# A change to a kernel

A Trainium2 kernel in raw Bass. Each change is traced through the code before it is run; then its result is given, and at the end why.

## The inputs

The reference program's inputs, by name, type and shape:

~~~text
L0_attn_x: float32 [16, 512, 128]
L0_attn_wave_w: float32 [16, 128]
L0_attn_wave_b: float32 [16]
L0_attn_kernel_w: float32 [512, 128]
L0_attn_kernel_b: float32 [512]
L0_attn_out_w: float32 [128, 128]
L0_ffn_w12: float32 [8, 512, 128]
L0_ffn_w3: float32 [8, 128, 256]
L0_ffn_gate_w: float32 [8, 128]
L0_c: float32 [16, 128]
L0_wmod: float32 [128, 768]
~~~

## The kernel

This version passes the check below.

~~~python
import concourse.bass as bass
from concourse import mybir
from contextlib import ExitStack
B, L, C = 16, 512, 128
HEADS, D, TAPS, BINS = 8, 16, 32, 64
P = 128
RES = 8
HP = 64
PAIRS = B // 2
NX = L + RES
NG = NX // 8
KROW = BINS + 4
KALL = HEADS * KROW
KHALF = KALL // 2
NV = NX + 2
DO = D + 1
NJ = L // P
TILES = RES * HEADS
UNIT = 2 ** 19
EXPERTS, FF = 8, 256
HALVES = FF // P
NTOK = 512
RPT = NTOK // P
EPS = 1e-5
MAX_FREQ, MIN_FREQ = 16.0, 1.0
def build(nc, x, wave_wT, wave_b, kern_wT, kern_b, out_wT, w12T, w3T, gateT, cT, wmod,
          c_rel, c_bin, c_tok, c_ident, c_iota, out):
    fp32, i32, u32 = mybir.dt.float32, mybir.dt.int32, mybir.dt.uint32
    ALU, ACT, AX = mybir.AluOpType, mybir.ActivationFunctionType, mybir.AxisListType
    def rows(ap, extra):
        return bass.AP(ap.tensor, ap.offset, [list(ap.ap[0])] + [list(e) for e in extra])
    xflat = x.rearrange("b l c -> (b l c)").rearrange("(i p n) -> p i n", i=PAIRS, p=P)
    oflat = out.rearrange("b l c -> (b l c)").rearrange("(i p n) -> i p n", i=PAIRS, p=P)
    modscr = nc.dram_tensor("mod_scratch", [B, 6 * C], fp32, kind="Internal")
    hscr = nc.dram_tensor("h_scratch", [PAIRS, 2 * L * C], fp32, kind="Internal")
    kscr = nc.dram_tensor("k_scratch", [PAIRS, RES, P * KALL], fp32, kind="Internal")
    ctx = ExitStack()
    with ctx:
        def sb(name, shape, dt=fp32):
            return ctx.enter_context(nc.sbuf_tensor(name, shape, dt))
        def pb(name):
            return ctx.enter_context(nc.psum_tensor(name, [P, 512], fp32))
        def sem(name):
            return ctx.enter_context(nc.semaphore(name))
        rel = sb("rel", [P, NV])
        binpos = sb("binpos", [P, BINS - 1])
        tokpos = sb("tokpos", [P, RES])
        ident = sb("ident", [P, P])
        iota = sb("iota", [P, EXPERTS])
        kw = sb("kw", [P, KALL])
        kbias = sb("kbias", [P, KALL])
        ww = sb("ww", [P, 2 * HEADS])
        wbias = sb("wbias", [P, 2 * HEADS])
        ow = sb("ow", [P, C])
        w12 = sb("w12", [P, EXPERTS * 2 * FF])
        w3 = sb("w3", [P, EXPERTS * HALVES, C])
        gw = sb("gw", [P, EXPERTS])
        ct = sb("ct", [P, B])
        cs = sb("cs", [P, B])
        wm = sb("wm", [P, 6 * C])
        mod = sb("mod", [B, 6 * C])
        msign = sb("msign", [B, C])
        mabs = sb("mabs", [B, C])
        xs = sb("xs", [P, PAIRS, RES * C])
        xc = sb("xc", [P, RES, C])
        mb = sb("mb", [P, 6, C])
        stats = sb("stats", [P, RES, 6])
        mv = sb("mv", [P, RES, 2])
        var = sb("var", [P, RES])
        std = sb("std", [P, RES])
        rstd = sb("rstd", [P, RES])
        rtmp = sb("rtmp", [P, RES])
        hn = sb("hn", [P, RES, C])
        ht = sb("ht", [P, RES, P])
        h2t = sb("h2t", [P, RES, P])
        xo = sb("xo", [P, RES, C])
        gb = sb("gb", [P, C])
        hjr = sb("hjr", [P, 2 * NJ, C])
        hj = sb("hj", [P, 2 * NJ, HEADS * DO])
        hedge = sb("hedge", [P, 2, C])
        wv = sb("wv", [P, RES, 2 * HEADS])
        freq = sb("freq", [P, RES, HEADS])
        shift = sb("shift", [P, RES, HEADS])
        inv = sb("inv", [P, RES, HEADS])
        pscale = sb("pscale", [P, RES, HEADS])
        pbias = sb("pbias", [P, RES, HEADS])
        dcap = sb("dcap", [P, RES, HEADS])
        ufloor = sb("ufloor", [P, RES, HEADS])
        posf = sb("posf", [P, RES, HEADS])
        left = sb("left", [P, RES, HEADS])
        wtot = sb("wtot", [P, RES, HEADS])
        kn = sb("kn", [P, RES, HEADS, KROW])
        kdiff = sb("kdiff", [P, 2, HEADS, BINS - 1])
        vq = sb("vq", [P, HEADS, BINS - 1])
        vq2 = sb("vq2", [P, 2, HEADS, BINS - 1])
        tq = sb("tq", [P, HEADS, BINS - 1], i32)
        tq2 = sb("tq2", [P, HEADS, BINS - 1], i32)
        tk = sb("tk", [P, HEADS, BINS - 1])
        red = sb("red", [P, HEADS])
        ks = sb("ks", [P, 2, KALL])
        vt = sb("vt", [P, 2, NV])
        xt = sb("xt", [P, 2, NV], i32)
        frac = sb("frac", [P, 2, 2, NV], i32)
        up = sb("up", [P, 2, NX])
        down = sb("down", [P, 2, NX])
        aup = sb("aup", [P, 2, NX])
        adown = sb("adown", [P, 2, NX])
        att = sb("att", [P, 2, 512])
        ys = sb("ys", [P, HEADS, DO])
        clip = sb("clip", [P, HEADS])
        clipl = sb("clipl", [P, HEADS])
        clipr = sb("clipr", [P, HEADS])
        ya = sb("ya", [P, C])
        yb = sb("yb", [P, C])
        yy = sb("yy", [P, RES, C])
        sc = sb("sc", [P, RES, EXPERTS])
        top = sb("top", [P, RES, 8])
        topi = sb("topi", [P, RES, 8], u32)
        topf = sb("topf", [P, RES, 8])
        gd = sb("gd", [P, RES])
        ge = sb("ge", [P, RES])
        g1 = sb("g1", [P, RES])
        g2 = sb("g2", [P, RES])
        gden = sb("gden", [P, RES])
        oh1 = sb("oh1", [P, RES, EXPERTS])
        oh2 = sb("oh2", [P, RES, EXPERTS])
        prob = sb("prob", [P, RES, EXPERTS])
        sh = sb("sh", [P, 2, NTOK])
        hid = sb("hid", [P, 2, HALVES, NTOK])
        acc = sb("acc", [P, RES, C])
        cell = sb("cell", [P, 1])
        pcell = sb("pcell", [P, 1])
        ps = [pb(f"ps{n}") for n in range(8)]
        ps_t, ps_k, ps_y, ps_e, ps_f = ps[0:2], ps[2:4], ps[2], ps[3], [ps[4:6], ps[6:8]]
        s_const, s_mod, s_modst, s_modld = sem("consts_loaded"), sem("mod_done"), sem("mod_stored"), sem("mod_loaded")
        s_silu, s_modps = sem("silu_done"), sem("mod_product")
        s_setup = sem("ones_set")
        s_xc, s_var, s_std, s_h = sem("x_copied"), sem("variance"), sem("deviation"), sem("h_ready")
        s_hst, s_hld, s_hj = sem("h_stored"), sem("h_loaded"), sem("hj_ready")
        s_tp, s_tc = sem("transposed"), sem("transposed_copied")
        s_wps, s_wv, s_tanh, s_par = sem("wave_product"), sem("wave_biased"), sem("tanh_done"), sem("params_ready")
        s_kps, s_kn, s_kst = sem("k_product"), sem("k_ready"), [sem(f"k_stored{n}") for n in range(RES)]
        s_vq, s_kdf, s_w = sem("bin_v_ready"), sem("bin_steps_ready"), sem("tap_counts_read")
        s_ksl = [sem(f"ks_loaded{n}") for n in range(2)]
        s_v, s_cl, s_d, s_up, s_down = sem("v_ready"), sem("v_clamped"), sem("fractions_ready"), sem("up_ready"), sem("down_ready")
        s_aup, s_adown = sem("up_weighted"), sem("down_weighted")
        s_at, s_atc, s_y = sem("a_transposed"), sem("a_copied"), sem("y_product")
        s_yu, s_yy = sem("y_read"), sem("y_ready")
        s_op, s_gp, s_gc, s_gd, s_ge = sem("out_product"), sem("gate_product"), sem("gate_used"), sem("gap_ready"), sem("gap_exp")
        s_f, s_si, s_hid, s_e, s_ac = sem("ff_product"), sem("silu_ready"), sem("hidden_ready"), sem("expert_product"), sem("expert_added")
        s_o, s_out, s_ch = sem("out_ready"), sem("out_stored"), sem("dve_step")
        s_end, s_fin = sem("pass_done"), sem("experts_gated")
        AHEAD = 3
        LAST = TILES + 4
        consts = [(rel[:], c_rel), (binpos[:], c_bin), (tokpos[:], c_tok), (ident[:], c_ident), (iota[:], c_iota),
                  (kw[:], kern_wT), (ww[:], wave_wT), (ow[:], out_wT), (gw[:], gateT),
                  (ct[:], cT), (wm[:], wmod), (w12[:], w12T), (w3[:], w3T.rearrange("k p c -> p k c"))]
        for dst, src, n in ((kbias, kern_b, KALL), (wbias, wave_b, 2 * HEADS)):
            consts.append((dst[:], bass.AP(src.tensor, src.offset, [[0, P], [1, n]])))
        NCONST = 16 * (len(consts) + PAIRS)
        NLN = RES + 1
        block = ctx.enter_context(nc.Block())
        @block.sync
        def _(sp):
            for dst, src in consts:
                sp.dma_start(dst, src).then_inc(s_const, 16)
            for i in range(PAIRS):
                sp.dma_start(xs[:, i, :], xflat[:, i, :]).then_inc(s_const, 16)
            sp.wait_ge(s_mod, 2)
            sp.dma_start(modscr[:, :], mod[:, :]).then_inc(s_modst, 16)
            sp.wait_ge(s_modst, 16)
            def snap(v):
                return v if isinstance(v, int) else sp.snap(v)
            def pinned(ap):
                return bass.AP(ap.tensor, snap(ap.offset), [list(e) for e in ap.ap])
            def pair(i):
                row = [modscr[bass.ds(2 * i + b, 1), :] for b in range(2)]
                row = [pinned(bass.AP(a.tensor, a.offset, [[0, HP], [1, 6 * C]])) for a in row]
                hall = hscr[bass.ds(i, 1), :]
                hst = pinned(hall.rearrange("o (p n) -> (o p) n", p=P))
                hin = pinned(hall.rearrange("o (q j c) -> (o j) q c", q=2 * NJ, j=P))
                edges = [(b, e, pinned(bass.AP(hall.tensor, hall.offset + (b * L + tok) * C, [[0, HP], [1, C]])))
                         for b in range(2) for e, tok in ((0, 0), (1, L - 1))]
                sp.wait_ge(s_end, snap(2 * i + 2))
                for b in range(2):
                    sp.dma_start(mb[HP * b:HP * b + HP, :, :].rearrange("p a c -> p (a c)"), row[b]).then_inc(s_modld, 16)
                n_h, n_hst = snap(i + 1), snap(16 * i + 16)
                sp.wait_ge(s_h, n_h)
                sp.dma_start(hst, hn[:, :, :].rearrange("p r c -> p (r c)")).then_inc(s_hst, 16)
                sp.wait_ge(s_hst, n_hst)
                sp.dma_start(hjr[:, :, :], hin).then_inc(s_hld, 16)
                for b, e, src in edges:
                    sp.dma_start(hedge[HP * b:HP * b + HP, e, :], src).then_inc(s_hld, 16)
                n_kst = snap(16 * i + 16)
                def bins_out(r):
                    dst = pinned(kscr[bass.ds(i, 1), r, :].rearrange("o (p n) -> (o p) n", p=P))
                    n_kn = snap(2 * (RES * i + r + 1))
                    sp.wait_ge(s_kn, n_kn)
                    sp.dma_start(dst, kn[:, r, :, :].rearrange("p h k -> p (h k)")).then_inc(s_kst[r], 16)
                def bins_in(r):
                    kr = kscr[bass.ds(i, 1), r, :]
                    src = [pinned(bass.AP(kr.tensor, kr.offset + b * HP * KALL + BINS // 2 + 1, [[KALL - 1, HP], [1, KALL]])) for b in range(2)]
                    if r == 0:
                        sp.wait_ge(s_kst[0], n_kst)
                    if r == 1:
                        for stored in s_kst[1:]:
                            sp.wait_ge(stored, n_kst)
                    if r >= 2:
                        sp.wait_ge(s_adown, snap(TILES * i + HEADS * (r - 1)))
                    for b in range(2):
                        sp.dma_start(ks[HP * b:HP * b + HP, r % 2, :], src[b]).then_inc(s_ksl[r % 2], 16)
                for r in range(RES):
                    bins_out(r)
                    if r == 2:
                        bins_in(0)
                for r in range(1, RES):
                    bins_in(r)
                if not (isinstance(i, int) and i == 0):
                    store(i - 1)
            def store(f):
                dst = pinned(oflat[bass.ds(f, 1), :, :].rearrange("o p n -> (o p) n"))
                sp.wait_ge(s_o, snap(f + 1))
                sp.dma_start(dst, xo[:, :, :].rearrange("p r c -> p (r c)")).then_inc(s_out, 16)
            pair(0)
            with sp.Fori(1, PAIRS) as i:
                pair(i)
            store(PAIRS - 1)
            sp.wait_ge(s_out, 16 * PAIRS)
        @block.gpsimd
        def _(pool):
            c_one = ident[:, 0:1]
            pool.wait_ge(s_const, NCONST)
            for q in range(2 * NJ):
                pool.memset(rows(hj[:, q, D:D + 1], [[DO, HEADS]]), 1.0).then_inc(s_setup, 1)
            pool.wait_ge(s_setup, 2 * NJ)
            def pair(i):
                pool.wait_ge(s_end, 2 * i + 2)
                pool.wait_ge(s_hld, 80 * (i + 1))
                pool.tensor_tensor(pcell[:, :], c_one, c_one, ALU.mult)
                for q in range(2 * NJ):
                    pool.tensor_copy(hj[:, q, :].rearrange("p (h d) -> p h d", d=DO)[:, :, 0:D],
                                     hjr[:, q, :].rearrange("p (h d) -> p h d", d=D)).then_inc(s_hj, 1)
                pool.wait_ge(s_par, i + 1)
                for r in range(RES):
                    if r >= 2:
                        pool.wait_ge(s_w, RES * i + r - 1)
                    if r >= 1:
                        pool.wait_ge(s_vq, 2 * (RES * i + r))
                    pool.tensor_tensor(vq[:, :, :], rows(binpos[:, :], [[0, HEADS], [1, BINS - 1]]),
                                       rows(pscale[:, r, :], [[1, HEADS], [0, BINS - 1]]), ALU.mult).then_inc(s_vq, 1)
                    pool.wait_ge(s_vq, 2 * (RES * i + r) + 1)
                    pool.tensor_tensor(vq2[:, r % 2, :, :], vq[:, :, :],
                                       rows(pbias[:, r, :], [[1, HEADS], [0, BINS - 1]]), ALU.add).then_inc(s_vq, 1)
                    pool.wait_ge(s_kn, 2 * (RES * i + r + 1))
                    pool.tensor_tensor(kdiff[:, r % 2, :, :], kn[:, r, :, 3:2 + BINS],
                                       kn[:, r, :, 2:1 + BINS], ALU.subtract).then_inc(s_kdf, 1)
            pair(0)
            with pool.Fori(1, PAIRS) as i:
                pair(i)
        @block.scalar
        def _(act):
            act.wait_ge(s_const, NCONST)
            act.activation(cs[:, :], ct[:, :], ACT.Silu).then_inc(s_silu, 1)
            act.wait_ge(s_modps, 2)
            for n in range(2):
                act.activation(mod[:, n * 384:n * 384 + 384], ps[n][0:B, 0:384], ACT.Copy).then_inc(s_silu, 1)
            def gated(f, t):
                u = (t - 1) // 2
                if t % 2 == 1 and u < 2 * EXPERTS * HALVES:
                    act.wait_ge(s_f, 32 * f + u + 1)
                    if u >= 2:
                        act.wait_ge(s_hid, 32 * f + u - 1)
                    act.activation(sh[:, u % 2, :], ps_f[u % 2][0][:, :], ACT.Silu).then_inc(s_si, 1)
            def pair(i, experts):
                act.wait_ge(s_end, 2 * i + 2)
                act.activation(xc[:, :, :].rearrange("p r c -> p (r c)"), xs[:, bass.ds(i, 1), :].rearrange("p o n -> p (o n)"),
                               ACT.Copy).then_inc(s_xc, 1)
                act.wait_ge(s_var, 2 * i + 1)
                act.activation(std[:, :], var[:, :], ACT.Sqrt).then_inc(s_std, 1)
                for n in range(2):
                    act.wait_ge(s_tp, 6 * i + n + 1)
                    act.activation(ht[:, 4 * n:4 * n + 4, :].rearrange("p r t -> p (r t)"), ps_t[n][:, :], ACT.Copy).then_inc(s_tc, 1)
                act.wait_ge(s_wv, i + 1)
                act.activation(freq[:, :, :], rows(wv[:, 0, 0:1], [[2, TILES]]), ACT.Tanh, scale=0.5).then_inc(s_tanh, 1)
                act.activation(shift[:, :, :], rows(wv[:, 0, 1:2], [[2, TILES]]), ACT.Tanh).then_inc(s_tanh, 1)
                act.wait_ge(s_par, i + 1)
                def scaled(t):
                    r, h = t // HEADS, t % HEADS
                    if t >= 2:
                        act.wait_ge(s_cl, 2 * (TILES * i + t - 1))
                    act.activation(vt[:, t % 2, :], rel[:, :], ACT.Identity, bias=pbias[:, r, h:h + 1],
                                   scale=pscale[:, r, h:h + 1]).then_inc(s_v, 1)
                def copied(t):
                    act.wait_ge(s_at, TILES * i + t + 1)
                    if t >= 2:
                        act.wait_ge(s_y, TILES * i + t - 1)
                    act.activation(att[:, t % 2, :], ps_t[t % 2][:, :], ACT.Copy).then_inc(s_atc, 1)
                scaled(0)
                scaled(1)
                for t in range(TILES):
                    r, h = t // HEADS, t % HEADS
                    act.wait_ge(s_d, TILES * i + t + 1)
                    if t >= 2:
                        act.wait_ge(s_aup, TILES * i + t - 1)
                    act.activation(up[:, t % 2, :], frac[:, t % 2, 0, 0:NX], ACT.Relu, bias=ufloor[:, r, h:h + 1]).then_inc(s_up, 1)
                    if t >= 2:
                        act.wait_ge(s_adown, TILES * i + t - 1)
                    act.activation(down[:, t % 2, :], frac[:, t % 2, 1, 1:NX + 1], ACT.Relu, bias=dcap[:, r, h:h + 1], scale=-1.0).then_inc(s_down, 1)
                    if t + 2 < TILES:
                        scaled(t + 2)
                    if t >= 1:
                        copied(t - 1)
                    if experts:
                        gated(i - 1, t)
                copied(TILES - 1)
                for n in range(2):
                    act.wait_ge(s_tp, 6 * i + 2 + n + 1)
                    act.activation(ht[:, 4 * n:4 * n + 4, :].rearrange("p r t -> p (r t)"), ps_t[n][:, :], ACT.Copy).then_inc(s_tc, 1)
                act.wait_ge(s_var, 2 * i + 2)
                act.activation(std[:, :], var[:, :], ACT.Sqrt).then_inc(s_std, 1)
                for n in range(2):
                    act.wait_ge(s_tp, 6 * i + 4 + n + 1)
                    act.activation(h2t[:, 4 * n:4 * n + 4, :].rearrange("p r t -> p (r t)"), ps_t[n][:, :], ACT.Copy).then_inc(s_tc, 1)
                act.wait_ge(s_gd, i + 1)
                act.activation(ge[:, :], gd[:, :], ACT.Exp).then_inc(s_ge, 1)
            pair(0, False)
            with act.Fori(1, PAIRS) as i:
                pair(i, True)
            for t in range(LAST):
                gated(PAIRS - 1, t)
        @block.tensor
        def _(pe):
            pe.wait_ge(s_silu, 1)
            for n in range(2):
                nc.tensor.matmul(ps[n][0:B, 0:384], cs[:, :], wm[:, n * 384:n * 384 + 384], start=True, stop=True).then_inc(s_modps, 1)
            pe.wait_ge(s_silu, 3)
            def pair(i, experts):
                def turned(src, n):
                    for r in range(4):
                        last = nc.tensor.transpose(ps_t[n][:, r * P:r * P + P], src[:, 4 * n + r, :], ident[:, :])
                    last.then_inc(s_tp, 1)
                pe.wait_ge(s_h, i + 1)
                for n in range(2):
                    turned(hn, n)
                pe.wait_ge(s_tc, 6 * i + 2)
                for r in range(RES):
                    last = nc.tensor.matmul(ps_f[1][1][:, r * 16:r * 16 + 16], ht[:, r, :], ww[:, :], start=True, stop=True)
                last.then_inc(s_wps, 1)
                for c in range(2 * RES):
                    cols = slice(KHALF * (c % 2), KHALF * (c % 2) + KHALF)
                    if c >= 2:
                        pe.wait_ge(s_kn, 2 * RES * i + c - 1)
                    nc.tensor.matmul(ps_k[c % 2][:, 0:KHALF], ht[:, c // 2, :], kw[:, cols], start=True, stop=True).then_inc(s_kps, 1)
                pe.wait_ge(s_kn, 2 * RES * (i + 1))
                pe.wait_ge(s_hj, 2 * NJ * (i + 1))
                def weigh(t):
                    r, h = t // HEADS, t % HEADS
                    pe.wait_ge(s_atc, TILES * i + t + 1)
                    if h == 0 and r >= 1:
                        pe.wait_ge(s_yu, RES * i + r)
                    for b in range(2):
                        for j in range(NJ):
                            last = nc.tensor.matmul(ps_y[HP * b:HP * b + HP, h * DO:h * DO + DO],
                                                    att[:, t % 2, j * P + HP * b:j * P + HP * b + HP],
                                                    hj[:, b * NJ + j, h * DO:h * DO + DO], start=(j == 0), stop=(j == NJ - 1))
                    last.then_inc(s_y, 1)
                for t in range(TILES):
                    r = t // HEADS
                    pe.wait_ge(s_aup, TILES * i + t + 1)
                    pe.wait_ge(s_adown, TILES * i + t + 1)
                    if t >= 2:
                        pe.wait_ge(s_atc, TILES * i + t - 1)
                    for j in range(NJ):
                        o = RES - r + j * P
                        dst = ps_t[t % 2][:, j * P:j * P + P]
                        nc.tensor.matmul(dst, aup[:, t % 2, o:o + P], ident[:, :], is_transpose=True, start=True, stop=False)
                        last = nc.tensor.matmul(dst, adown[:, t % 2, o - 1:o - 1 + P], ident[:, :], is_transpose=True, start=False, stop=True)
                    last.then_inc(s_at, 1)
                    if t >= 1:
                        weigh(t - 1)
                    if experts:
                        experts_step(i - 1, t)
                weigh(TILES - 1)
                if experts:
                    for t in range(TILES, LAST):
                        experts_step(i - 1, t)
                pe.wait_ge(s_yy, RES * (i + 1))
                for n in range(2):
                    turned(yy, n)
                pe.wait_ge(s_tc, 6 * i + 4)
                for r in range(RES):
                    last = nc.tensor.matmul(ps_k[r // 4][:, (r % 4) * C:(r % 4) * C + C], ht[:, r, :], ow[:, :], start=True, stop=True)
                last.then_inc(s_op, 1)
                pe.wait_ge(s_gc, i + 1)
                for n in range(2):
                    turned(hn, n)
                pe.wait_ge(s_tc, 6 * i + 6)
                for r in range(RES):
                    last = nc.tensor.matmul(ps_t[0][:, r * 8:r * 8 + 8], h2t[:, r, :], gw[:, :], start=True, stop=True)
                last.then_inc(s_gp, 1)
            def experts_step(f, t):
                u, v = t // 2, (t - 5) // 4
                if t % 2 == 0 and u < 2 * EXPERTS * HALVES:
                    q, e, k = u // 16, u // 2 % EXPERTS, u % 2
                    if u >= 2:
                        pe.wait_ge(s_hid, 32 * f + u - 1)
                    for part in range(2):
                        o = e * 2 * FF + part * FF + k * P
                        last = nc.tensor.matmul(ps_f[u % 2][part][:, :], w12[:, o:o + P],
                                                h2t[:, RPT * q:RPT * q + RPT, :].rearrange("p r t -> p (r t)"), start=True, stop=True)
                    last.then_inc(s_f, 1)
                if t % 4 == 1 and 0 <= v < 2 * EXPERTS:
                    e = v % EXPERTS
                    pe.wait_ge(s_hid, 32 * f + 2 * v + 2)
                    if v >= 1:
                        pe.wait_ge(s_ac, 64 * f + RPT * v)
                    for m in range(RPT):
                        for k in range(HALVES):
                            last = nc.tensor.matmul(ps_e[:, m * C:m * C + C], hid[:, v % 2, k, m * P:m * P + P],
                                                    w3[:, e * HALVES + k, :], start=(k == 0), stop=(k == HALVES - 1))
                    last.then_inc(s_e, 1)
            pair(0, False)
            with pe.Fori(1, PAIRS) as i:
                pair(i, True)
            for t in range(LAST):
                experts_step(PAIRS - 1, t)
        CHAIN = chain_len()
        @block.vector
        def _(dve):
            n = [0]
            base = [0]
            def link(ins):
                n[0] += 1
                ins.then_inc(s_ch, 1)
                dve.wait_ge(s_ch, base[0] + n[0])
            def fence():
                nc.vector.memset(cell[:, :], 0.0)
            dve.wait_ge(s_silu, 3)
            for a in (1, 4):
                link(nc.vector.tensor_scalar(mod[:, a * C:a * C + C], mod[:, a * C:a * C + C], 1.0, None, ALU.add))
            for a in (2, 5):
                g = mod[:, a * C:a * C + C]
                nc.vector.tensor_scalar(msign[:, :], g, 0.0, 2.0, ALU.is_ge, ALU.mult)
                link(nc.vector.scalar_tensor_tensor(mabs[:, :], g, -1.0, g, ALU.mult, ALU.max))
                link(nc.vector.tensor_scalar(mabs[:, :], mabs[:, :], 0.25, None, ALU.max))
                link(nc.vector.tensor_scalar(msign[:, :], msign[:, :], -1.0, None, ALU.add))
                nc.vector.tensor_tensor(g, msign[:, :], mabs[:, :], ALU.mult).then_inc(s_mod, 1)
                dve.wait_ge(s_mod, 1 if a == 2 else 2)
            setup = n[0]
            nc.vector.memset(cell[:, :], 0.0).then_inc(s_end, 2)
            def experts_step(f, t):
                u, v = (t - 2) // 2, (t - 7) // 4
                if t % 2 == 0 and 0 <= u < 2 * EXPERTS * HALVES:
                    dve.wait_ge(s_si, 32 * f + u + 1)
                    if u >= 4:
                        dve.wait_ge(s_e, 16 * f + u // 2 - 1)
                    nc.vector.tensor_tensor(hid[:, u // 2 % 2, u % 2, :], sh[:, u % 2, :], ps_f[u % 2][1][:, :], ALU.mult).then_inc(s_hid, 1)
                if t % 4 == 3 and 0 <= v < 2 * EXPERTS:
                    q, e = v // EXPERTS, v % EXPERTS
                    dve.wait_ge(s_e, 16 * f + v + 1)
                    if e:
                        dve.wait_ge(s_ac, 64 * f + RPT * v)
                    for m in range(RPT):
                        r = q * RPT + m
                        o = ps_e[:, m * C:m * C + C]
                        if e == 0:
                            nc.vector.tensor_scalar(acc[:, r, :], o, prob[:, r, 0:1], None, ALU.mult).then_inc(s_ac, 1)
                        else:
                            nc.vector.scalar_tensor_tensor(acc[:, r, :], o, prob[:, r, e:e + 1], acc[:, r, :], ALU.mult, ALU.add).then_inc(s_ac, 1)
            def finished(f):
                dve.wait_ge(s_ac, 64 * f + 64)
                nc.vector.tensor_tensor(acc[:, :, :], acc[:, :, :], rows(gb[:, :], [[0, RES], [1, C]]), ALU.mult).then_inc(s_fin, 1)
                dve.wait_ge(s_fin, f + 1)
                nc.vector.tensor_tensor(xo[:, :, :], xo[:, :, :], acc[:, :, :], ALU.add).then_inc(s_o, 1)
            def pair(i, experts):
                n[0] = 0
                base[0] = CHAIN * i + setup
                T0 = TILES * i
                def normed(which, src, scale, bias, done):
                    for r in range(RES):
                        ins = nc.vector.bn_stats(stats[:, r, :], src[:, r, :])
                    link(ins)
                    fence()
                    for r in range(RES):
                        ins = nc.vector.bn_aggr(mv[:, r, :], stats[:, r, :])
                    link(ins)
                    nc.vector.tensor_scalar(var[:, :], rows(mv[:, 0, 1:2], [[2, RES]]), EPS, None, ALU.add).then_inc(s_var, 1)
                    dve.wait_ge(s_std, 2 * i + which + 1)
                    link(nc.vector.reciprocal(rstd[:, :], std[:, :]))
                    link(nc.vector.tensor_tensor(rtmp[:, :], rstd[:, :], rstd[:, :], ALU.mult))
                    link(nc.vector.tensor_tensor(rtmp[:, :], rtmp[:, :], var[:, :], ALU.mult))
                    link(nc.vector.tensor_scalar(rtmp[:, :], rtmp[:, :], -0.5, 1.5, ALU.mult, ALU.add))
                    link(nc.vector.tensor_tensor(rstd[:, :], rstd[:, :], rtmp[:, :], ALU.mult))
                    for r in range(RES):
                        ins = nc.vector.tensor_scalar(hn[:, r, :], src[:, r, :], mv[:, r, 0:1], rstd[:, r:r + 1], ALU.subtract, ALU.mult)
                    link(ins)
                    link(nc.vector.tensor_tensor(hn[:, :, :], hn[:, :, :], rows(mb[:, scale, :], [[0, RES], [1, C]]), ALU.mult))
                    nc.vector.tensor_tensor(hn[:, :, :], hn[:, :, :], rows(mb[:, bias, :], [[0, RES], [1, C]]), ALU.add).then_inc(done, 1)
                dve.wait_ge(s_xc, i + 1)
                dve.wait_ge(s_modld, 32 * (i + 1))
                normed(0, xc, 1, 0, s_h)
                dve.wait_ge(s_wps, i + 1)
                nc.vector.tensor_tensor(wv[:, :, :], ps_f[1][1][:, 0:RES * 16].rearrange("p (r w) -> p r w", w=16),
                                        rows(wbias[:, :], [[0, RES], [1, 2 * HEADS]]), ALU.add).then_inc(s_wv, 1)
                dve.wait_ge(s_tanh, 2 * (i + 1))
                half = (MAX_FREQ - MIN_FREQ) / 2
                link(nc.vector.tensor_scalar(freq[:, :, :], freq[:, :, :], half, MIN_FREQ + half, ALU.mult, ALU.add))
                link(nc.vector.reciprocal(inv[:, :, :], freq[:, :, :]))
                nc.vector.tensor_tensor(left[:, :, :], freq[:, :, :], shift[:, :, :], ALU.mult)
                link(nc.vector.tensor_scalar(pscale[:, :, :], inv[:, :, :], float(UNIT), None, ALU.mult))
                nc.vector.tensor_scalar(pbias[:, :, :], shift[:, :, :], -float(UNIT), 15.5 * UNIT - 1, ALU.mult, ALU.add)
                nc.vector.tensor_scalar(dcap[:, :, :], pscale[:, :, :], -1.0, None, ALU.add)
                link(nc.vector.tensor_scalar(posf[:, :, :], freq[:, :, :], 1.0 / UNIT, None, ALU.mult))
                nc.vector.tensor_scalar(ufloor[:, :, :], pscale[:, :, :], -float(UNIT - 1), 0.0, ALU.add, ALU.min)
                link(nc.vector.tensor_tensor(left[:, :, :], left[:, :, :], rows(tokpos[:, :], [[1, RES], [0, HEADS]]), ALU.add))
                nc.vector.tensor_scalar(left[:, :, :], left[:, :, :], L / 2.0, None, ALU.is_lt).then_inc(s_par, 1)
                def total(r):
                    dve.wait_ge(s_vq, 2 * (RES * i + r + 1))
                    link(nc.vector.tensor_scalar(tq[:, :, :], vq2[:, r % 2, :, :], -1.0, float(TAPS * UNIT - 1), ALU.max, ALU.min))
                    link(nc.vector.tensor_scalar(tq2[:, :, :], tq[:, :, :], 19, None, ALU.arith_shift_right))
                    dve.wait_ge(s_kdf, RES * i + r + 1)
                    link(nc.vector.scalar_tensor_tensor(tk[:, :, :], tq2[:, :, :], 1.0, kdiff[:, r % 2, :, :], ALU.add, ALU.mult))
                    link(nc.vector.reduce_sum(red[:, :], tk[:, :, :], AX.X))
                    nc.vector.scalar_tensor_tensor(wtot[:, r, :], rows(kn[:, r, 0, 1 + BINS:2 + BINS], [[KROW, HEADS]]), float(TAPS), red[:, :],
                                                   ALU.mult, ALU.subtract).then_inc(s_w, 1)
                def clamped(t):
                    dve.wait_ge(s_v, T0 + t + 1)
                    if t >= 1:
                        dve.wait_ge(s_d, T0 + t)
                    nc.vector.tensor_scalar(xt[:, 0, :], vt[:, t % 2, :], -float(UNIT), float((TAPS - 1) * UNIT), ALU.max, ALU.min).then_inc(s_cl, 1)
                    nc.vector.tensor_scalar(xt[:, 1, :], vt[:, t % 2, :], -1.0, float(TAPS * UNIT - 1), ALU.max, ALU.min).then_inc(s_cl, 1)
                def fractions(t):
                    dve.wait_ge(s_cl, 2 * (T0 + t + 1))
                    if t >= 2:
                        dve.wait_ge(s_up, T0 + t - 1)
                        dve.wait_ge(s_down, T0 + t - 1)
                    nc.vector.tensor_scalar(frac[:, t % 2, :, :], xt[:, :, :], UNIT - 1, None, ALU.bitwise_and).then_inc(s_d, 1)
                def weighted(t, part, out_, ready, done):
                    r, h = t // HEADS, t % HEADS
                    dve.wait_ge(ready, T0 + t + 1)
                    if t >= 2:
                        dve.wait_ge(s_at, T0 + t - 1)
                    ins = nc.vector.tensor_tensor(out_[:, t % 2, :].rearrange("p (g k) -> p g k", k=8), part[:, t % 2, :].rearrange("p (g k) -> p g k", k=8),
                                                  rows(ks[:, r % 2, h * KROW:h * KROW + 1], [[1, NG], [0, 8]]), ALU.mult)
                    ins.then_inc(done, 1)
                def combined(r):
                    dve.wait_ge(s_y, T0 + HEADS * (r + 1))
                    if r == 0:
                        dve.wait_ge(s_hld, 80 * (i + 1))
                    dve.wait_ge(s_w, RES * i + r + 1)
                    nc.vector.tensor_tensor(ys[:, :, :], ps_y[:, 0:HEADS * DO].rearrange("p (h d) -> p h d", d=DO),
                                            rows(posf[:, r, :], [[1, HEADS], [0, DO]]), ALU.mult).then_inc(s_yu, 1)
                    dve.wait_ge(s_yu, RES * i + r + 1)
                    link(nc.vector.tensor_tensor(clip[:, :], wtot[:, r, :], rows(ys[:, 0, D:D + 1], [[DO, HEADS]]), ALU.subtract))
                    link(nc.vector.tensor_tensor(clipl[:, :], clip[:, :], left[:, r, :], ALU.mult))
                    link(nc.vector.tensor_tensor(clipr[:, :], clip[:, :], clipl[:, :], ALU.subtract))
                    v = [a[:, :].rearrange("p (h d) -> p h d", d=D) for a in (ya, yb)]
                    nc.vector.tensor_tensor(v[0], hedge[:, 0, :].rearrange("p (h d) -> p h d", d=D), rows(clipl[:, :], [[1, HEADS], [0, D]]), ALU.mult)
                    link(nc.vector.tensor_tensor(v[1], hedge[:, 1, :].rearrange("p (h d) -> p h d", d=D), rows(clipr[:, :], [[1, HEADS], [0, D]]), ALU.mult))
                    link(nc.vector.tensor_tensor(ya[:, :], ya[:, :], yb[:, :], ALU.add))
                    nc.vector.tensor_tensor(yy[:, r, :].rearrange("p (h d) -> p h d", d=D), v[0], ys[:, :, 0:D], ALU.add).then_inc(s_yy, 1)
                for c in range(2 * RES):
                    dve.wait_ge(s_kps, 2 * RES * i + c + 1)
                    nc.vector.tensor_tensor(rows(kn[:, c // 2, HEADS // 2 * (c % 2), 0:1], [[1, KHALF]]), ps_k[c % 2][:, 0:KHALF],
                                            kbias[:, KHALF * (c % 2):KHALF * (c % 2) + KHALF], ALU.add).then_inc(s_kn, 1)
                    if c in (7, 11, 15):
                        total((c - 7) // 4)
                clamped(0)
                fractions(0)
                for t in range(TILES):
                    r, h = t // HEADS, t % HEADS
                    if t + 1 < TILES:
                        clamped(t + 1)
                    if h == 0:
                        dve.wait_ge(s_ksl[r % 2], 32 * (RES // 2 * i + r // 2 + 1))
                    weighted(t, up, aup, s_up, s_aup)
                    if t + 1 < TILES:
                        fractions(t + 1)
                    weighted(t, down, adown, s_down, s_adown)
                    if h == 1 and r >= 1:
                        combined(r - 1)
                    if h == 4 and r + AHEAD < RES:
                        total(r + AHEAD)
                    if experts:
                        experts_step(i - 1, t)
                if experts:
                    for t in range(TILES, LAST):
                        experts_step(i - 1, t)
                    finished(i - 1)
                    dve.wait_ge(s_out, 16 * i)
                combined(RES - 1)
                dve.wait_ge(s_op, i + 1)
                for m in range(2):
                    o = ps_k[m][:, :].rearrange("p (r c) -> p r c", c=C)
                    link(nc.vector.tensor_tensor(hn[:, 4 * m:4 * m + 4, :], o, rows(mb[:, 2, :], [[0, 4], [1, C]]), ALU.mult))
                link(nc.vector.tensor_tensor(xo[:, :, :], xc[:, :, :], hn[:, :, :], ALU.add))
                normed(1, xo, 4, 3, s_gc)
                dve.wait_ge(s_gp, i + 1)
                link(nc.vector.tensor_copy(sc[:, :, :], ps_t[0][:, 0:RES * 8].rearrange("p (r e) -> p r e", e=8)))
                fence()
                for r in range(RES):
                    ins = nc.vector.max(top[:, r, :], sc[:, r, :])
                link(ins)
                fence()
                for r in range(RES):
                    ins = nc.vector.max_index(topi[:, r, :], top[:, r, :], sc[:, r, :])
                link(ins)
                nc.vector.tensor_tensor(gd[:, :], rows(top[:, 0, 1:2], [[8, RES]]), rows(top[:, 0, 0:1], [[8, RES]]), ALU.subtract).then_inc(s_gd, 1)
                link(nc.vector.tensor_copy(topf[:, :, :], topi[:, :, :]))
                it = rows(iota[:, :], [[0, RES], [1, EXPERTS]])
                nc.vector.tensor_tensor(oh1[:, :, :], it, rows(topf[:, 0, 0:1], [[8, RES], [0, EXPERTS]]), ALU.is_equal)
                nc.vector.tensor_tensor(oh2[:, :, :], it, rows(topf[:, 0, 1:2], [[8, RES], [0, EXPERTS]]), ALU.is_equal)
                dve.wait_ge(s_ge, i + 1)
                link(nc.vector.tensor_scalar(gden[:, :], ge[:, :], 1.0, None, ALU.add))
                link(nc.vector.reciprocal(g1[:, :], gden[:, :]))
                link(nc.vector.tensor_tensor(g2[:, :], g1[:, :], ge[:, :], ALU.mult))
                nc.vector.tensor_tensor(oh1[:, :, :], oh1[:, :, :], rows(g1[:, :], [[1, RES], [0, EXPERTS]]), ALU.mult)
                link(nc.vector.tensor_tensor(oh2[:, :, :], oh2[:, :, :], rows(g2[:, :], [[1, RES], [0, EXPERTS]]), ALU.mult))
                link(nc.vector.tensor_tensor(prob[:, :, :], oh1[:, :, :], oh2[:, :, :], ALU.add))
                nc.vector.tensor_copy(gb[:, :], mb[:, 5, :]).then_inc(s_end, 2)
                assert n[0] == CHAIN, n[0]
            pair(0, False)
            with dve.Fori(1, PAIRS) as i:
                pair(i, True)
            for t in range(LAST):
                experts_step(PAIRS - 1, t)
            finished(PAIRS - 1)
def chain_len():
    norm = 2 + 5 + 2
    params = 5
    bins = RES * 4
    tiles = 0
    combine = RES * 5
    tail = 3
    gate = 3 + 1 + 3 + 2
    return 2 * norm + params + bins + tiles + combine + tail + gate
def kernel(**inputs):
    import numpy as np
    import concourse.bacc as bacc
    from concourse.bass_utils import run_bass_kernel_spmd as run
    f = np.float32
    g = {k: np.asarray(v) for k, v in inputs.items()}
    p = np.arange(P)
    tok = 8 * (p % HP)
    cols = (BINS * np.arange(HEADS)[:, None] + np.clip(np.arange(KROW) - 2, 0, BINS - 1)[None, :]).reshape(-1)
    arrays = {
        "x": g["L0_attn_x"],
        "wave_wT": g["L0_attn_wave_w"].T, "wave_b": g["L0_attn_wave_b"],
        "kern_wT": g["L0_attn_kernel_w"].T[:, cols], "kern_b": g["L0_attn_kernel_b"][cols],
        "out_wT": g["L0_attn_out_w"].T,
        "w12T": g["L0_ffn_w12"].reshape(EXPERTS * 2 * FF, C).T,
        "w3T": g["L0_ffn_w3"].transpose(0, 2, 1).reshape(EXPERTS * HALVES, P, C),
        "gateT": g["L0_ffn_gate_w"].T, "cT": g["L0_c"].T, "wmod": g["L0_wmod"],
        "c_rel": (np.arange(NV)[None, :] - 8 - tok[:, None]).astype(f),
        "c_bin": np.broadcast_to(8 * np.arange(1, BINS) - L // 2, (P, BINS - 1)).astype(f),
        "c_tok": (tok[:, None] + np.arange(RES)[None, :]).astype(f),
        "c_ident": np.eye(P, dtype=f),
        "c_iota": np.broadcast_to(np.arange(EXPERTS), (P, EXPERTS)).astype(f),
    }
    nc = bacc.Bacc("TRN2", target_bir_lowering=False, num_devices=1)
    data, args = {}, []
    for name, a in arrays.items():
        a = np.ascontiguousarray(a)
        data[f"in_{name}"] = a
        args.append(nc.dram_tensor(f"in_{name}", a.shape, mybir.dt.from_np(a.dtype), kind="ExternalInput").ap())
    args.append(nc.dram_tensor("out_0", (B, L, C), mybir.dt.float32, kind="ExternalOutput").ap())
    build(nc, *args)
    r = run(nc, [data], core_ids=[0])
    return r.results[0]["out_0"]
~~~

## The check

Each version is built for the chip and then run in the instruction-level simulator with its race detector on. The run must end, and the outputs must be finite and agree with the reference within bounds. A version can fail by a data race, a semaphore race, a deadlock, NaN or inf, wrong values, a read of memory that it has not written, or a refusal by the build. The simulator fills memory that was never written with NaN and refuses most reads of bytes that still belong to an earlier tile.

## Change 1, to the kernel above

~~~diff
--- before.py
+++ after.py
@@ -17,6 +17,7 @@
 NJ = L // P
 TILES = RES * HEADS
 UNIT = 2 ** 19
+RING = 3
 EXPERTS, FF = 8, 256
 HALVES = FF // P
 NTOK = 512
@@ -57,7 +58,6 @@
         gw = sb("gw", [P, EXPERTS])
         ct = sb("ct", [P, B])
         cs = sb("cs", [P, B])
-        wm = sb("wm", [P, 6 * C])
         mod = sb("mod", [B, 6 * C])
         msign = sb("msign", [B, C])
         mabs = sb("mabs", [B, C])
@@ -103,8 +103,8 @@
         frac = sb("frac", [P, 2, 2, NV], i32)
         up = sb("up", [P, 2, NX])
         down = sb("down", [P, 2, NX])
-        aup = sb("aup", [P, 2, NX])
-        adown = sb("adown", [P, 2, NX])
+        aup = sb("aup", [P, RING, NX])
+        adown = sb("adown", [P, RING, NX])
         att = sb("att", [P, 2, 512])
         ys = sb("ys", [P, HEADS, DO])
         clip = sb("clip", [P, HEADS])
@@ -128,6 +128,7 @@
         sh = sb("sh", [P, 2, NTOK])
         hid = sb("hid", [P, 2, HALVES, NTOK])
         acc = sb("acc", [P, RES, C])
+        wm = acc[:, 0:6, :].rearrange("p a c -> p (a c)")
         cell = sb("cell", [P, 1])
         pcell = sb("pcell", [P, 1])
         ps = [pb(f"ps{n}") for n in range(8)]
@@ -151,10 +152,10 @@
         s_o, s_out, s_ch = sem("out_ready"), sem("out_stored"), sem("dve_step")
         s_end, s_fin = sem("pass_done"), sem("experts_gated")
         AHEAD = 3
-        LAST = TILES + 4
+        LAST = TILES + 5
         consts = [(rel[:], c_rel), (binpos[:], c_bin), (tokpos[:], c_tok), (ident[:], c_ident), (iota[:], c_iota),
                   (kw[:], kern_wT), (ww[:], wave_wT), (ow[:], out_wT), (gw[:], gateT),
-                  (ct[:], cT), (wm[:], wmod), (w12[:], w12T), (w3[:], w3T.rearrange("k p c -> p k c"))]
+                  (ct[:], cT), (wm, wmod), (w12[:], w12T), (w3[:], w3T.rearrange("k p c -> p k c"))]
         for dst, src, n in ((kbias, kern_b, KALL), (wbias, wave_b, 2 * HEADS)):
             consts.append((dst[:], bass.AP(src.tensor, src.offset, [[0, P], [1, n]])))
         NCONST = 16 * (len(consts) + PAIRS)
@@ -265,9 +266,9 @@
             for n in range(2):
                 act.activation(mod[:, n * 384:n * 384 + 384], ps[n][0:B, 0:384], ACT.Copy).then_inc(s_silu, 1)
             def gated(f, t):
-                u = (t - 1) // 2
-                if t % 2 == 1 and u < 2 * EXPERTS * HALVES:
-                    act.wait_ge(s_f, 32 * f + u + 1)
+                u = (t - 2) // 2
+                if t % 2 == 0 and 0 <= u < 2 * EXPERTS * HALVES:
+                    act.wait_ge(s_f, 64 * f + 2 * u + 1)
                     if u >= 2:
                         act.wait_ge(s_hid, 32 * f + u - 1)
                     act.activation(sh[:, u % 2, :], ps_f[u % 2][0][:, :], ACT.Silu).then_inc(s_si, 1)
@@ -308,10 +309,11 @@
                     act.activation(down[:, t % 2, :], frac[:, t % 2, 1, 1:NX + 1], ACT.Relu, bias=dcap[:, r, h:h + 1], scale=-1.0).then_inc(s_down, 1)
                     if t + 2 < TILES:
                         scaled(t + 2)
-                    if t >= 1:
-                        copied(t - 1)
+                    if t >= 2:
+                        copied(t - 2)
                     if experts:
                         gated(i - 1, t)
+                copied(TILES - 2)
                 copied(TILES - 1)
                 for n in range(2):
                     act.wait_ge(s_tp, 6 * i + 2 + n + 1)
@@ -373,13 +375,14 @@
                     for j in range(NJ):
                         o = RES - r + j * P
                         dst = ps_t[t % 2][:, j * P:j * P + P]
-                        nc.tensor.matmul(dst, aup[:, t % 2, o:o + P], ident[:, :], is_transpose=True, start=True, stop=False)
-                        last = nc.tensor.matmul(dst, adown[:, t % 2, o - 1:o - 1 + P], ident[:, :], is_transpose=True, start=False, stop=True)
+                        nc.tensor.matmul(dst, aup[:, t % RING, o:o + P], ident[:, :], is_transpose=True, start=True, stop=False)
+                        last = nc.tensor.matmul(dst, adown[:, t % RING, o - 1:o - 1 + P], ident[:, :], is_transpose=True, start=False, stop=True)
                     last.then_inc(s_at, 1)
-                    if t >= 1:
-                        weigh(t - 1)
+                    if t >= 2:
+                        weigh(t - 2)
                     if experts:
                         experts_step(i - 1, t)
+                weigh(TILES - 2)
                 weigh(TILES - 1)
                 if experts:
                     for t in range(TILES, LAST):
@@ -399,26 +402,26 @@
                     last = nc.tensor.matmul(ps_t[0][:, r * 8:r * 8 + 8], h2t[:, r, :], gw[:, :], start=True, stop=True)
                 last.then_inc(s_gp, 1)
             def experts_step(f, t):
-                u, v = t // 2, (t - 5) // 4
-                if t % 2 == 0 and u < 2 * EXPERTS * HALVES:
+                u, part, v, g = t // 2, t % 2, (t - 6) // 4, (t - 6) % 4
+                if u < 2 * EXPERTS * HALVES:
                     q, e, k = u // 16, u // 2 % EXPERTS, u % 2
-                    if u >= 2:
+                    if u >= 2 and part == 0:
                         pe.wait_ge(s_hid, 32 * f + u - 1)
-                    for part in range(2):
-                        o = e * 2 * FF + part * FF + k * P
-                        last = nc.tensor.matmul(ps_f[u % 2][part][:, :], w12[:, o:o + P],
-                                                h2t[:, RPT * q:RPT * q + RPT, :].rearrange("p r t -> p (r t)"), start=True, stop=True)
-                    last.then_inc(s_f, 1)
-                if t % 4 == 1 and 0 <= v < 2 * EXPERTS:
+                    o = e * 2 * FF + part * FF + k * P
+                    nc.tensor.matmul(ps_f[u % 2][part][:, :], w12[:, o:o + P],
+                                     h2t[:, RPT * q:RPT * q + RPT, :].rearrange("p r t -> p (r t)"), start=True, stop=True).then_inc(s_f, 1)
+                if g < 2 and 0 <= v < 2 * EXPERTS:
                     e = v % EXPERTS
-                    pe.wait_ge(s_hid, 32 * f + 2 * v + 2)
-                    if v >= 1:
-                        pe.wait_ge(s_ac, 64 * f + RPT * v)
-                    for m in range(RPT):
+                    if g == 0:
+                        pe.wait_ge(s_hid, 32 * f + 2 * v + 2)
+                        if v >= 1:
+                            pe.wait_ge(s_ac, 64 * f + RPT * v)
+                    for m in (2 * g, 2 * g + 1):
                         for k in range(HALVES):
                             last = nc.tensor.matmul(ps_e[:, m * C:m * C + C], hid[:, v % 2, k, m * P:m * P + P],
                                                     w3[:, e * HALVES + k, :], start=(k == 0), stop=(k == HALVES - 1))
-                    last.then_inc(s_e, 1)
+                    if g == 1:
+                        last.then_inc(s_e, 1)
             pair(0, False)
             with pe.Fori(1, PAIRS) as i:
                 pair(i, True)
@@ -449,13 +452,14 @@
             setup = n[0]
             nc.vector.memset(cell[:, :], 0.0).then_inc(s_end, 2)
             def experts_step(f, t):
-                u, v = (t - 2) // 2, (t - 7) // 4
-                if t % 2 == 0 and 0 <= u < 2 * EXPERTS * HALVES:
+                u, v = (t - 3) // 2, (t - 8) // 4
+                if t % 2 == 1 and 0 <= u < 2 * EXPERTS * HALVES:
                     dve.wait_ge(s_si, 32 * f + u + 1)
+                    dve.wait_ge(s_f, 64 * f + 2 * u + 2)
                     if u >= 4:
                         dve.wait_ge(s_e, 16 * f + u // 2 - 1)
                     nc.vector.tensor_tensor(hid[:, u // 2 % 2, u % 2, :], sh[:, u % 2, :], ps_f[u % 2][1][:, :], ALU.mult).then_inc(s_hid, 1)
-                if t % 4 == 3 and 0 <= v < 2 * EXPERTS:
+                if t % 4 == 0 and 0 <= v < 2 * EXPERTS:
                     q, e = v // EXPERTS, v % EXPERTS
                     dve.wait_ge(s_e, 16 * f + v + 1)
                     if e:
@@ -538,9 +542,9 @@
                 def weighted(t, part, out_, ready, done):
                     r, h = t // HEADS, t % HEADS
                     dve.wait_ge(ready, T0 + t + 1)
-                    if t >= 2:
-                        dve.wait_ge(s_at, T0 + t - 1)
-                    ins = nc.vector.tensor_tensor(out_[:, t % 2, :].rearrange("p (g k) -> p g k", k=8), part[:, t % 2, :].rearrange("p (g k) -> p g k", k=8),
+                    if t >= RING:
+                        dve.wait_ge(s_at, T0 + t - RING + 1)
+                    ins = nc.vector.tensor_tensor(out_[:, t % RING, :].rearrange("p (g k) -> p g k", k=8), part[:, t % 2, :].rearrange("p (g k) -> p g k", k=8),
                                                   rows(ks[:, r % 2, h * KROW:h * KROW + 1], [[1, NG], [0, 8]]), ALU.mult)
                     ins.then_inc(done, 1)
                 def combined(r):
@@ -577,7 +581,7 @@
                     if t + 1 < TILES:
                         fractions(t + 1)
                     weighted(t, down, adown, s_down, s_adown)
-                    if h == 1 and r >= 1:
+                    if h == 2 and r >= 1:
                         combined(r - 1)
                     if h == 4 and r + AHEAD < RES:
                         total(r + AHEAD)
~~~

### Trace

1. The hunks in order.
- `RING = 3` is a new constant.
- The buffer `wm` is removed and becomes a view of `acc[:, 0:6, :]`, 768 fp32 per partition.
- `aup` and `adown` go from 2 to 3 slots.
- `LAST` becomes TILES + 5 = 69.
- In consts, `wm[:]` becomes `wm`.
- ACT `gated` moves to even t with u=(t-2)//2 and waits s_f at 64f+2u+1.
- ACT `copied` lags by 2.
- PE transposes read slot t%3 and `weigh` lags by 2.
- PE `experts_step` spreads each u over two t and each v over two t, so s_f rises 64 per pass.
- DVE `experts_step` is shifted by one and gains an s_f wait.
- `weighted` uses the ring of 3 and waits s_at at T0+t-2.
- `combined(r-1)` moves to h == 2.

2. Space. `aup` and `adown` each grow by 520·4 = 2080 bytes, 4160 together; `wm` frees 3072, so the net is +1088. The total must be near the limit to matter. Large items in bytes: kw 2176, kbias 2176, w12 16384, w3 8192, mod 3072, xs 32768, xc 4096, mb 3072, hn, ht, h2t, xo 16384, hjr 4096, hj 8·136·4 = 4352, kn 17408, kdiff 4032, vq 2016, vq2 4032, tq, tq2, tk 6048, ks 4352, vt 4176, xt 4176, frac 8352, up and down 8320, aup and adown 12480, att 4096, yy 4096, sh 4096, hid 8192, acc 4096, rel 2088. These come to about 200000 bytes, and the small ones add about 10 to 11 KB: ident 512, ow 512, cs/ct 128, msign/mabs 1024, gb 512, ya/yb 1024, hedge 1024, ys 544, wv 512, ten arrays of 256, top and sc group about 2 KB. This is near the limit of about 208 KiB, so an exact sum follows.

3. Exact sum, running total: rel 2088; binpos 252 → 2340; tokpos 32 → 2372; ident 512 → 2884; iota 32 → 2916; kw, kbias 4352 → 7268; ww, wbias 128 → 7396; ow 512 → 7908; w12 16384 → 24292; w3 8192 → 32484; gw 32 → 32516; ct, cs 128 → 32644; mod 3072 → 35716; msign, mabs 1024 → 36740; xs 32768 → 69508; xc 4096 → 73604; mb 3072 → 76676; stats 192, mv 64, var/std/rstd/rtmp 128 → 77060; hn, ht, h2t, xo 16384 → 93444; gb 512 → 93956; hjr 4096 → 98052; hj 4352 → 102404; hedge 1024 → 103428; wv 512 → 103940; ten [8,8] arrays 2560 → 106500; kn 17408 → 123908; kdiff 4032 → 127940; vq 2016 → 129956; vq2 4032 → 133988; tq, tq2, tk 6048 → 140036; red 32 → 140068; ks 4352 → 144420; vt, xt 8352 → 152772 (522·2·4 = 4176 each); frac 8352 → 161124; up, down 8320 → 169444; aup, adown 12480 → 181924; att 4096 → 186020; ys 544 → 186564; clips 96 → 186660; ya, yb 1024 → 187684; yy 4096 → 191780; sc, top, topi, topf 1024 → 192804; gd to gden 160 → 192964; oh1, oh2, prob 768 → 193732; sh 4096 → 197828; hid 8192 → 206020; acc 4096 → 210116; cells 8 → 210124. Against about 212,800 this leaves about 2,700 bytes. Padding of small tiles to 32 bytes adds little: about 24 for each of rel, vt, xt, frac, 28 for the cells, 4 and 16 for others. It fits.

4. `wm` as an alias. The constant DMA writes acc[:,0:6,:]; PE reads it in the modulation matmuls after `s_silu` 1, which ACT raises after `s_const` NCONST. Does the first `acc` write follow? DVE waits `s_silu` 3 at the start, and ACT reaches that after `s_modps` 2, which the matmuls raise on completion. The first `acc` write is in pass 1. Ordered. `wm[:, n*384:...]` slices an AP; "p a c -> p (a c)" is contiguous, and the DMA destination `wm` is an AP of [128,768]. Legal. Every `acc[:, r, :]` is written at e==0 before it is read.

5. PE expert counts. u=t//2 is below 32 for t<64, so there are 64 s_f increments per f. ACT at u waits 64f+2u+1, the part 0 product. DVE waits 64f+2u+2, part 1. PE matmuls complete in program order, so the counts are monotone. For u>=2, part 0 waits `s_hid` 32f+u-1, meaning hid u-2 finished: this frees both ps_f[u%2] banks, since the DVE product of u-2 read bank [1] and had waited on s_si for the read of bank [0]. Part 1 follows in PE order. For u=0,1 in a new f, the previous f's products finished before `finished`, and `s_fin` and s_end follow. Pass i's wave product in ps_f[1][1] is read by DVE before s_wv; PE reaches experts only after s_aup, which DVE raises later. Closed.

6. h2t lifetime. It is rewritten in the tail of pass i after PE `turned`, whose experts come earlier in PE order and whose s_tp increment completes after those matmuls. Closed.

7. `gated` in ACT. t even, u=(t-2)//2: t=2 gives u=0, t=62 gives u=30, t=64 gives u=31. The loop `for t in range(TILES)` in `pair` runs to t=63 only. For u=31, `gated(i-1, 64)` is needed. Before, t=63 gave u=31 within TILES, so no loop beyond TILES was needed. The new code shows no such loop in ACT `pair`: after the t loop come `copied(TILES - 2)`, `copied(TILES - 1)`, then waits on s_tp. So within passes 1 to 7 the Silu of u=31 is never issued, and s_si gains only 31.

8. Consequence. In pass i=1, DVE in `for t in range(TILES, LAST)` runs t=65: u=(65-3)//2=31 and waits `s_si` ≥ 32·0+31+1 = 32. ACT has raised s_si 31 times and then waits s_tp 6·1+3 = 9. Does PE raise that independently of DVE? PE after weigh(63) runs t=64..68: v=(66-6)//4=15 at t=66 waits `s_hid` 2·15+2 = 32; s_hid is at 31. PE blocks there. So `turned(yy)` is not reached, ACT is held at s_tp 9, and DVE at s_si 32. The cycle is closed: no other engine raises s_si.

9. Could the hang come earlier? Stepping t in pass 1: PE at t issues transposes(t), weigh(t-2), part of u. ACT at t issues copied(t-2), needing s_at of t-2. weigh(t-2) needs s_atc t-1, that is copied(t-2), issued at ACT's step t after up/down of t, which need s_d t+1. DVE clamps t+1 and fractions t+1 need s_up of t-1. All are earlier steps. PE at even t with u=t/2 waits hid u-2, issued by DVE at 2(u-2)+3 = t-1; that needs gated u-2 at ACT t-2, which follows copied(t-4). Fine.

10. `combined(r-1)` at h==2, t=8r+2, waits s_y 8r, that is weigh(8r-1) at PE step 8r+1, which needs s_aup and s_adown of 8r+1, issued earlier by DVE. weigh(8r) at PE step 8r+2 waits s_yu for combined(r-1); that PE step needs aup(8r+2), which DVE issues before combined. Fine. ks slot r%2 is released on s_adown, unaffected.

11. Ring slots. weighted t overwrites slot t%3 after s_at T0+t-2, the transpose of t-3. For t<3 in a new pass, combined(7) of the preceding pass waited s_y 64, behind all transposes. copied(t-2) writing att waits s_y of its t-2 predecessor. Bank ps_t[t%2] is rewritten after s_atc t-1, the copy of t-2, issued at ACT's step t. Fine.

12. ps_e: v=0 at t=6,7 writes all four columns groups; v≥1 waits s_ac for v-1, issued by DVE at t=4v+4 against PE's t=4v+6. DVE's hid write at u≥4 waits s_e u//2-1: u=4 at t=11 needs e of v=0, issued at PE t=7. Fine. The last v=15 on DVE is t=68, inside LAST 69.

13. Weighing. The first pass (i=0, experts False) runs clean. In the loop's first pass, three engines stop for ever: ACT lacks `gated(i-1, 64)`, PE holds at s_hid 32, DVE at s_si 32. This holds on every schedule, and no race or wrong value precedes it. The simulator should report a deadlock in pass 1.

Verdict before the run: it deadlocks (chance of passing: 3 in 100).

### Result

The version deadlocked.

~~~text
DeadlockException: Deadlock detected!
simulate(): machine quiescent with 6 timeline(s) still parked — deadlock:
  Core 0: DVE waits for ACT, ACT waits for PE, PE waits for DVE.
  The program has branches, so an instruction said to be still to come may never run.
  Core 0: DVE is stuck at I-9477 (RegisterAlu, just before kernel.py:461): silu_ready (Sem153) is 31 and must be >= 32. ACT I-1341 (Activation, kernel.py:274) adds 1 on each pass of its loop, and ACT is stuck in that loop at I-2405; 62 more instructions would add to it.
  Core 0: ACT is stuck at I-2405 (Activation, kernel.py:320): transposed (Sem114) is 8 and must be >= 9. PE I-3906 (Matmult, kernel.py:342) adds 1 on each pass of its loop, and PE is stuck in that loop at I-5762; 5 more instructions would add to it.
  Core 0: PE is stuck at I-5762 (RegisterAlu, just before kernel.py:421): hidden_ready (Sem154) is 31 and must be >= 32. DVE I-7728 (TensorTensor, kernel.py:461) adds 1 on each pass of its loop, and DVE is stuck in that loop at I-9477; 63 more instructions would add to it.
  Core 0: PL is stuck at I-9938 (FusedRegOps, just before kernel.py:240): pass_done (Sem160) is 4 and must be >= 6. DVE I-9654 (TensorCopy, kernel.py:624) would add 2, but comes 113 instructions after I-9477, where DVE is stuck.
  Core 0: SP is stuck at I-9936 (FusedRegOps, just before kernel.py:224): out_ready (Sem157) is 0 and must be >= 1. DVE I-9492 (TensorTensor, kernel.py:478) would add 1, but comes 10 instructions after I-9477, where DVE is stuck; 1 more instruction would add to it.
~~~

## Trying a fix

Steps 7 and 8 found it: `silu_ready` 31 of 32 (DVE), `transposed` 8 of 9 (ACT), `hidden_ready` 31 of 32 (PE). The shifted `gated` puts u=31 at t=64, so ACT's `pair` needs the drain loop past TILES that PE and DVE have.

~~~diff
--- before.py
+++ after.py
@@ -316,4 +316,7 @@
                 copied(TILES - 2)
                 copied(TILES - 1)
+                if experts:
+                    for t in range(TILES, LAST):
+                        gated(i - 1, t)
                 for n in range(2):
                     act.wait_ge(s_tp, 6 * i + 2 + n + 1)
~~~

At t=64 ACT waits for `s_f` 64f+63, raised at PE step 62, and `s_hid` 32f+30, raised at DVE step 61. Neither needs the new Silu, so DVE, PE and ACT then proceed. Steps 65 to 68 issue nothing, and the final loop already reaches t=64. No buffer grows. The risk left is a race in the ring in a later pass, which the deadlock kept from running; the waits recounted for the ring and the `wm` alias hold. Chance of passing: 91 in 100.

The patched version passed the check.

The pass confirms the missing Silu as the cause of the deadlock, and the patch cures it; the patched version was not run on a chip. It issues u = 31 inside each pass from 1 on, undoes no line of change 1 and gives up no overlap. The printed code shows no second place to mend: the PE and DVE drains and ACT's last loop already run to `LAST`. The ring and the `wm` alias were not tested alone.

## Why change 1 failed

The rule comes from the code: a wait needs its full count of increments, and here nothing but `gated` raises `s_si`, so a Silu that ACT's loop body leaves out cannot be made up by another engine. Before the change `u = (t - 1) // 2` on odd t put the last u at t = 63, the last step of `range(TILES)`. A chip would hang too, since the instruction is missing from the loop; this was not run on a chip.

The trace in hindsight. Step 7 decided it, by listing which t yields u = 31 and where ACT's loop ends, and step 8 closed the cycle; both hold. Step 3's padding figures are too high for three tiles: to a multiple of 32 bytes `vt` and `xt` need 16 each and `frac` none; its conclusion that the version fits stands. Step 13 names the three engines of the cycle; the message also lists SP and PL parked behind DVE. The pass of the patched version agrees, in the simulator, with what the trace concluded on space, the `wm` alias, the ring of three and the moved `combined`.

To carry over. When a change delays a software-pipelined stage by a step, compute the last t of that stage on every engine and check that each engine's loop, or a drain after it, reaches that t ahead of any wait on that engine that depends on it, in every pass and not only after the last.
